# A change to a kernel

A Trainium2 kernel in Tile. Each change is traced through the code before it is run; then its result is given, and at the end why.

## The inputs

From the reference program:

~~~python
kernel_name = 'mk_adj_preln_d1_adj_256_c98efe'
def setup_inputs(seed: int = 0):
    np.random.seed(seed)
    _w = jnp.asarray
    def _rec_inputs():
        import jax
        import jax.numpy as jnp
        _gk = jax.random.key(seed)
        x = 7.22e-05 + 1 * jax.random.normal(jax.random.fold_in(_gk, 1), (32, 512, 256), jnp.float32)
        _w = (1.0 + jnp.arange(512, dtype=jnp.float32)) ** -0.5
        _w = _w / _w.mean()
        _pij = jnp.clip(0.0625 * _w[:, None] * _w[None, :], 0.0, 1.0)
        _a = jax.random.uniform(jax.random.fold_in(_gk, 2), (32, 512, 512)) < _pij
        _a = jnp.logical_or(_a, jnp.swapaxes(_a, -1, -2))
        _a = jnp.logical_or(_a, jnp.eye(512, dtype=bool))
        _af = _a.astype(jnp.float32)
        adj = _af
        return x, adj
    x, adj = _rec_inputs()
    def _L0_gnn_setup():
        import jax, jax.numpy as jnp
        import numpy as np
        from jax import lax
        DIM = 256
        EPS = 1e-05
        def _bn(h, g, b, m, v):
            scale = g / jnp.sqrt(v + EPS)
            return h * scale[None, :, None] + (b - m * scale)[None, :, None]
        def _conv1d(h, w, pad):
            return lax.conv_general_dilated(h, w, window_strides=(1,), padding=[(pad, pad)], dimension_numbers=('NCH', 'OIH', 'NCH'))
        key = jax.random.key(seed)
        ks = jax.random.split(key, 16)
        bs, n, d = (16, 2048, DIM)
        s = 0.05
        return {'x': jax.random.normal(ks[0], (bs, n, d), jnp.float32), 'mask': jnp.ones((bs, n, n), jnp.float32), 'w_se': jax.random.normal(ks[1], (3, d), jnp.float32) * s, 'b_se': jnp.zeros((3,), jnp.float32), 'conv1_w': jax.random.normal(ks[2], (d, d, 1), jnp.float32) * s, 'bn1_g': jnp.ones((d,), jnp.float32), 'bn1_b': jnp.zeros((d,), jnp.float32), 'bn1_m': jnp.zeros((d,), jnp.float32), 'bn1_v': jnp.ones((d,), jnp.float32), 'conv2_w': jax.random.normal(ks[3], (d, d, 17), jnp.float32) * s, 'bn2_g': jnp.ones((d,), jnp.float32), 'bn2_b': jnp.zeros((d,), jnp.float32), 'bn2_m': jnp.zeros((d,), jnp.float32), 'bn2_v': jnp.ones((d,), jnp.float32), 'w_msg': jax.random.normal(ks[4], (d, d), jnp.float32) * s, 'b_msg': jnp.zeros((d,), jnp.float32), 'w_ih': jax.random.normal(ks[5], (3 * d, 2 * d), jnp.float32) * s, 'b_ih': jnp.zeros((3 * d,), jnp.float32), 'w_hh': jax.random.normal(ks[6], (3 * d, d), jnp.float32) * s, 'b_hh': jnp.zeros((3 * d,), jnp.float32)}
    _L0_gnn_all = _L0_gnn_setup()
    _L0_gnn_in = {k: v for k, v in _L0_gnn_all.items() if k in ('w_se', 'b_se', 'conv1_w', 'bn1_g', 'bn1_b', 'bn1_m', 'bn1_v', 'conv2_w', 'bn2_g', 'bn2_b', 'bn2_m', 'bn2_v', 'w_msg', 'b_msg', 'w_ih', 'b_ih', 'w_hh', 'b_hh', )}
    del _L0_gnn_all
    return {
        "x": x,
        "adj": adj,
        "L0_gnn_w_se": _L0_gnn_in["w_se"],
        "L0_gnn_b_se": _L0_gnn_in["b_se"],
        "L0_gnn_conv1_w": _L0_gnn_in["conv1_w"],
        "L0_gnn_bn1_g": _L0_gnn_in["bn1_g"],
        "L0_gnn_bn1_b": _L0_gnn_in["bn1_b"],
        "L0_gnn_bn1_m": _L0_gnn_in["bn1_m"],
        "L0_gnn_bn1_v": _L0_gnn_in["bn1_v"],
        "L0_gnn_conv2_w": _L0_gnn_in["conv2_w"],
        "L0_gnn_bn2_g": _L0_gnn_in["bn2_g"],
        "L0_gnn_bn2_b": _L0_gnn_in["bn2_b"],
        "L0_gnn_bn2_m": _L0_gnn_in["bn2_m"],
        "L0_gnn_bn2_v": _L0_gnn_in["bn2_v"],
        "L0_gnn_w_msg": _L0_gnn_in["w_msg"],
        "L0_gnn_b_msg": _L0_gnn_in["b_msg"],
        "L0_gnn_w_ih": _L0_gnn_in["w_ih"],
        "L0_gnn_b_ih": _L0_gnn_in["b_ih"],
        "L0_gnn_w_hh": _L0_gnn_in["w_hh"],
        "L0_gnn_b_hh": _L0_gnn_in["b_hh"],
    }
~~~

## The kernel

This version passes the check below. Parts that the changes do not touch are left out, as marked.

~~~python
from contextlib import ExitStack
import concourse.bass as bass
import concourse.tile as tile
from concourse import mybir
from concourse.masks import make_identity
from concourse._compat import with_exitstack
F32 = mybir.dt.float32
AF = mybir.ActivationFunctionType
ALU = mybir.AluOpType
PSUM = bass.MemoryType.PSUM
P = 128
EPS = 1e-5
# ... lines 13 to 19 left out
_COL = {}
_NCOL = 0
# ... lines 22 to 25 left out
G = 4
U = 29
Q = 18
STARTS = (0, 116, 252, 388, 523, 658, 793, 928)
NG = len(STARTS) - 1
UG = max(j - i for i, j in zip(STARTS, STARTS[1:]))
PER = (STARTS[-1] - STARTS[1]) / (NG - 1) / U
TURNED = 8
LEAD = 9
# ... lines 35 to 39 left out
def kernel_body(
# ... lines 41 to 51 left out
    w_ih: bass.AP,
    w_hh: bass.AP,
    out: bass.AP,
):
    nc = tc.nc
    B, N, D = x.shape
    NT = N // P
    ND = D // P
    NH, NZ, RV = ND * UG, 2 * ND * UG, ND * (UG + 1)
# ... lines 61 to 105 stand in the diff
            matmul(ps, lhsT, rhs, start=(i == 0), stop=(i == len(pairs) - 1))
    def bank():
        return gps.tile([P, N], F32, name="ps_g")
    LATER = []
    def later(t, f):
        LATER.append((t, f))
        LATER.sort(key=lambda e: e[0])
    def settle():
        while LATER:
# ... lines 115 to 121 stand in the diff
        STORES.append(run)
        later(t, run)
    def settle_stores():
        while STORES:
# ... lines 126 to 132 stand in the diff
    ND_ = {(b, d): dram.tile([P, N], F32, name=f"nd{b}_{d}") for b in range(B) for d in range(ND)}
    begun = told = 0
    def fetch(b, xs=None):
# ... lines 136 to 172 stand in the diff
        dve.tensor_tensor(XC[b], XC[b], HB[b], op=ALU.add)
        RES[b] = 1e9
        def relu():
            act.activation(XC[b], XC[b], AF.Relu)
            RES[b] = act.free + LAG
        later(dve.free + 0.3, relu)
    def load_sums(b, d):
# ... lines 180 to 209 stand in the diff
        sh = const.tile([P, ND], F32, name=f"{name}_shift")
        rs = front.tile([P, ND], F32, name="bn_rs", bufs=1)
        rsqrt(rs, v)
        dve.tensor_tensor(sc, g, rs, op=ALU.mult)
        t = front.tile([P, ND], F32, name="bn_t", bufs=1)
        dve.tensor_tensor(t, m, sc, op=ALU.mult)
        dve.tensor_tensor(sh, bb, t, op=ALU.subtract)
        return sc, sh
    h1 = const.tile([P, Q * RV], F32)
    def input_of(g):
        return h1[:, : Q * sizes(g)[3]].rearrange("p (q i v) -> p q i v", q=Q, i=ND)
    def zeros(g):
        at = input_of(g)
# ... lines 223 to 231 stand in the diff
            self.masks, self.asked = {}, 0
# ... lines 233 to 241 stand in the diff
            for k in range(self.asked, min(self.asked + more, NT * B)):
                b, c = k // NT, k % NT
# ... lines 244 to 253 stand in the diff
                self.asked = k + 1
    gr = Graphs()
    def norm(b):
        xs = XS[b]
        st = front.tile([P, NT, 6], F32, name="st")
        mv = front.tile([P, NT, 2], F32, name="mv")
        rstd = front.tile([P, NT], F32, name="rstd")
        shift = front.tile([P, NT], F32, name="shift")
        step = NT // 2 if b == 0 else NT
# ... lines 263 to 269 left out
        for c0 in range(0, NT, step):
# ... lines 271 to 275 left out
            for c in range(c0, c0 + step):
                act.activation(
                    xs[:, c, :], xs[:, c, :], AF.Identity if b < TURNED else AF.Relu,
                    bias=shift[:, c : c + 1], scale=rstd[:, c : c + 1],
                )
                if c % 2:
                    yield act.free + LAG
    def norm_some(b):
        if now < NORM_AT[b]:
            return False
        NORM_AT[b] = next(NORMS[b], NORM_AT[b])
        if NORMS[b].gi_frame is None:
            del NORMS[b]
        return True
    def norm_t(b, d):
        xn = XS[b]
        if d == 0:
            settle_stores()
            HT[b] = front.tile([P, ND, N], F32, name="hT", bufs=2)
        ps = bank()
# ... lines 296 to 301 left out
    def conv1(g, b, o):
        hT = HT[b] if g == 0 else HR[b]
        v0, at = U * b - STARTS[g], input_of(g)
        first, last = max(0, -v0), min(U, sizes(g)[0] - v0)
        n0 = Q * first - LEAD if first else 0
        n1 = Q * last + LEAD if last < U else N
        ps = bank()
# ... lines 309 to 317 left out
        for q, v, k, n in parts:
            src = bass.AP(ps.tensor, ps.offset + n - n0, [ps.ap[0], (1, LEAD), (Q, k)])
# ... lines 320 to 328 left out
    def fives(src, n, rv, new, again=None):
        flat = src.rearrange("p q e -> p (q e)")
        def get(k, some=n):
            return src[:, k : k + 3 * some - 2 : 3, :]
# ... lines 333 to 385 left out
    WD = [dram.tile([P, 3, ND, D], F32, name=f"wd{n}") for n in range(25)]
    def taps_of(get, new, inplace):
        t = new()
        dve.scalar_tensor_tensor(t, get(1), 2.0, get(0), op0=ALU.mult, op1=ALU.add)
        dve.scalar_tensor_tensor(t, get(2), 4.0, t, op0=ALU.mult, op1=ALU.add)
# ... lines 391 to 394 left out
        dve.tensor_tensor(t, get(0), get(1), op=ALU.subtract)
        dve.tensor_tensor(t, t, get(2), op=ALU.add)
        yield t
        s = t if inplace else new()
        dve.scalar_tensor_tensor(s, get(1), 2.0, t, op0=ALU.mult, op1=ALU.add)
        yield s
    WS, W_AT = [], []
    RING = 6
# ... lines 403 to 405 left out
    def new_w():
        nonlocal taken
        taken += 1
        return cv.tile([P, ND, D], F32, name="w", bufs=RING)
    def weights_first():
# ... lines 411 to 418 left out
        for j1 in ORDER:
# ... lines 420 to 431 left out
            for j2 in ORDER:
                gg = []
                for i in range(ND):
                    gg.append(next(inner[i]))
                    yield 0.0
                yield dve.free + 0.1
                W_BASE.append(taken)
                w = [new_w(), new_w()]
                for k in range(2):
                    for i in range(ND):
# ... lines 442 to 448 stand in the diff
    def weights_again():
        for m in range(25, 25 * NG):
            W_BASE.append(taken)
            w = {}
            for k in (1,) if m % 25 == LONE else (2, 0, 1):
# ... lines 454 to 462 stand in the diff
            pass
    thirds = set()
    def third_weight(m):
        if m in thirds or m % 25 == LONE:
            return
# ... lines 468 to 474 stand in the diff
    sums_at = 0.0
    read = 0
    def sum_all(to=1e9):
        nonlocal summed_to
        while SUMS and summed_to < to:
            summed_to += 1
            SUMS.pop(0)[1]()
    def summed(g):
        nonlocal read
        y = None
        _, nh, nz, _ = sizes(g)
        def columns(name, **more):
            return cv.tile([P, NZ], F32, name=name, **more)[:, :nz]
        def add(dst, a, b, op=ALU.add):
            SUMS.append((sums_at, lambda: dve.tensor_tensor(dst, a, b, op=op)))
# ... lines 490 to 493 left out
        def more(dst, a, k, b, op=ALU.add):
# ... lines 495 to 497 left out
        def both(dst, ps):
# ... lines 499 to 501 left out
            else:
                for k, half in enumerate(ps):
                    n = half.shape[-1]
                    act.activation(dst[:, k * n : (k + 1) * n], half, AF.Copy)
                    if k == 0:
                        bank_at = act.free + LAG
# ... lines 508 to 552 left out
    EVAC, PARTS = [], []
    def batches(g):
        return range(STARTS[g] // U, (STARTS[g + 1] - 1) // U + 1)
    def evacuate():
# ... lines 557 to 560 left out
        nu, nh, _, _ = sizes(g)
        v0 = U * b - STARTS[g]
        first, last = max(0, -v0), min(U, nu - v0)
        c = o * nu + v0 + first
        ys = y.rearrange("p e f (h n) -> p (e f) h n", h=2)
        if g == 0 and b < 2:
            if o == 0:
                XC[b] = late.tile([P, ND, N], F32, name="xconv", bufs=2)
            full = N // Q
            for dst, src in (
                (XC[b][:, o, : Q * full].rearrange("p (u h k) -> p k h u", h=2, k=9), ys[:, :, :, c : c + full]),
                (XC[b][:, o, Q * full :], ys[:, : N - Q * full, 0, c + full]),
            ):
                act.activation(
# ... lines 575 to 581 stand in the diff
            part.rearrange("p (u h k) -> p k h u", h=2, k=9),
# ... lines 583 to 594 stand in the diff
    XC, XC_AT, RES, evacuated = {}, {}, {}, {}
    X2, X_AT, XD = [], [], {}
    at_product = 0
    wide = in_product = exp_waits = False
    pair = None
    freed, made, made_at, bank_at = -1, 0, 0.0, 0.0
# ... lines 601 to 603 left out
    xs = all_operands()
    def operand_some():
# ... lines 606 to 608 left out
        if len(X2) == 25 * (made - 1) and now < made_at:
            return False
        got = next(xs)
        if got is not None:
            X2.append(got)
            X_AT.append(dve.free + LAG)
            if len(X2) % 25 == 21:
                freed = len(X2) // 25
        return True
    prepare, prepare_at = weights_first(), 26.0
    def prepare_some():
        nonlocal prepare_at
        if len(WS) >= 25 or len(WS) >= at_product + 3 or now < prepare_at:
            return False
        prepare_at = next(prepare)
        return True
    def convolution():
        nonlocal at_product, cps, wide, in_product, pair
        def product(ps, *terms, clear=(True, True)):
            for o in range(ND):
                pairs = [
                    (w[k][:, i, o * P : (o + 1) * P], t[:, at + i * (nu + 1) : at + i * (nu + 1) + nu])
                    for k, t, at in terms
# ... lines 632 to 639 left out
        done = None
        def hand():
            nonlocal done, in_product
            in_product = False
            if done is not None:
                got, done = done, None
                sums.send(got)
        for g in range(NG):
            sums = summed(g)
            next(sums)
# ... lines 650 to 656 stand in the diff
            for n in range(25):
                at_product = m = 25 * g + n
                if n == 6:
                    yield lambda: not EVAC
                load_weights(W_BASE[m] if m < len(W_BASE) else taken)
                if m == 24:
                    yield lambda: len(WS) >= 25
                if late is None and len(WS) >= 25:
                    late_pools()
                yield lambda: len(X2) > m and len(WS) > m
                if 25 <= m + 1 < 50 and W_AT[m + 1] <= now:
                    third_weight(m + 1)
                for k in (m, m + 1):
                    if 25 <= k < len(X2) and k not in XD and k % 25 != LONE:
                        XD[k] = ends(X2[k], sizes(k // 25)[3])
                        X_AT[k] = dve.free + LAG
                yield max(X_AT[m], W_AT[m], bank_at if g > 0 else 0.0)
                if exp_waits:
                    yield lambda: not exp_waits
                    yield bank_at
# ... lines 677 to 701 left out
                WS[m] = X2[m] = None
                done = ps if g > 0 else [ps]
                if g > 0:
                    later(now + 0.3, hand)
                at_product = m + 1
                yield now
                if g > 0:
                    yield lambda: done is None
            hand()
# ... lines 711 to 721 stand in the diff
            for k in range(2)
        ]
    wih = whh = wsum = tsum = None
    def weight_sums():
        for k, w in enumerate((whh, wih)):
            a11, a12 = w[:, 0, :D], w[:, 1, :D]
            a21, a22 = w[:, 0, D : 2 * D], w[:, 1, D : 2 * D]
            s1, s2, s4 = (wsum[:, k, j, :] for j in range(3))
            dve.tensor_tensor(s1, a21, a22, op=ALU.add)
# ... lines 731 to 733 left out
    OPEN, NEW, NEW_DONE, NEW_B, MIXED = 0, [], [], [FIRST_FAST], [0, 0]
    UPDATED, LEFT = [0, 0], [0]
    T_AT, T_STEP = {}, {}
    sums_free = [FIRST_FAST, FIRST_FAST]
    def data_sums(b):
        step = T_STEP.get(b, 0)
# ... lines 740 to 759 left out
        ps = bank()[:, : D + 3]
# ... lines 761 to 766 left out
    def factors():
        aug, augl = gr.aug, gr.augl
# ... lines 769 to 776 left out
    def factors_t():
        settle_stores()
        ps = bank()
        turn(ps[:, :P], gr.augl.rearrange("p c k -> p (c k)"))
        act.activation(gr.left, ps[:, :P], AF.Copy)
        ps = bank()
        for c in range(NT):
# ... lines 784 to 790 stand in the diff
        else:
            extra = pair[1]
# ... lines 793 to 803 stand in the diff
        if (b, c) not in gr.masks:
            gr.ask(NT * b + c + 1 - gr.asked)
        if b < TURNED:
            m, ps = gr.masks.pop((b, c)), bank()
            for k in range(NT):
                turn(ps[:, k * P : (k + 1) * P], m[:, k * P : (k + 1) * P])
            part = at[:, :, c * P : (c + 1) * P]
            dve.tensor_tensor(part, ps.rearrange("p (k n) -> p k n", k=NT), part, op=ALU.mult)
# ... lines 812 to 817 left out
    def gather(b, msg, at, d):
        ps = bank()
        matmul_sum(ps, [(msg[:, c, d * P : (d + 1) * P], at[:, c, :]) for c in range(NT)])
        sums = gr.right if d == 0 else at[:, 0, :]
        act.activation(sums, ps, AF.Copy)
        store_at(act.free + 0.4, ND_[b, d], sums)
    XB = x.rearrange("b (k i) d -> b i k d", i=32)
    OB = out.rearrange("b (k i) d -> b i k d", i=32)
# ... lines 826 to 832 stand in the diff
    def load_res(b, o):
        if (b, o) not in XR:
            XR[b, o] = late.tile([P, Q * U], F32, name="part", bufs=2)[:, :N]
            blocks(XR[b, o], XB[b], o)
    def begin(b):
        nonlocal begun, turning
        if b >= TURNED:
# ... lines 840 to 851 stand in the diff
            for o in range(ND):
                dve.transpose(HT[b][:, o, :], xb[:, o, :])
# ... lines 854 to 860 stand in the diff
            return
        if b == 2:
            yield lambda: told > 0
        yield lambda: b not in NORMS
# ... lines 865 to 870 stand in the diff
                if b < 2 or b >= G:
                    load(b + (G if b < 2 else 2))
            yield now
# ... lines 874 to 879 stand in the diff
            yield now
        HT.pop(b, None)
    def graph(b):
        nonlocal told, exp_waits
# ... lines 884 to 900 stand in the diff
        settle_stores()
        at = front.tile([P, NT, N], F32, name="at", bufs=1)
        if in_product:
            exp_waits = True
            yield lambda: not in_product
            yield bank_at
# ... lines 907 to 918 stand in the diff
            yield now
    def gates(b):
        nonlocal gating, OPEN
# ... lines 922 to 935 stand in the diff
            return slice(g * D + o * P, g * D + (o + 1) * P)
        def products(ps, o, g, ks, then=None, of=None, clear=True):
            sources = ((whh, 0), (wih, 0), (wih, ND))
            of = of or ks
            for k in ks:
                w, at = sources[k]
# ... lines 942 to 953 left out
        def mix_next(r, ps_n, z, o, s):
            MIXED[0] += 1
            act.activation(
                r[:, s], ps_n[:, s], AF.Tanh,
                bias=vec[:, _COL["b_ih"] + 2 * ND + o : _COL["b_ih"] + 2 * ND + o + 1],
# ... lines 959 to 981 left out
        def mix_ahead(z, o):
            load_res(b, o)
            y = XR[b, o]
            zh = late.tile([P, Q * U], F32, name="part", bufs=2)[:, :N]
            turned = late.tile([P, N], F32, name="o_sb", bufs=1)
            dve.scalar_tensor_tensor(zh, z, 1.0, hT[:, o, :], op0=ALU.add, op1=ALU.mult)
            dve.tensor_scalar(z, z, -0.5, 0.5, op0=ALU.mult, op1=ALU.add)
            dve.transpose(turned, zh)
            dve.scalar_tensor_tensor(y, turned, 0.5, y, op0=ALU.mult, op1=ALU.add)
        def store(y, o, s):
            for g in range(P // 32):
                at = slice(32 * g, 32 * g + 32)
# ... lines 994 to 1006 stand in the diff
            yield now
            hidden, at, then, last = NEW_DONE[0]
            hidden()
            if at() == 0.0:
                settle()
                hidden()
            yield at()
# ... lines 1014 to 1264 left out
        for n, some in sorted(first, key=lambda e: e[0]):
# ... lines 1266 to 1273 left out
        for _ in range(3):
# ... lines 1275 to 1294 left out
    def all_begins():
        for b in range(G, B):
            yield lambda: b in XS and not rows_wait
            yield from begin(b)
    rows_wait = turning = False
    def all_rows():
        nonlocal rows_wait
        for b in range(G):
            yield from begin(b)
            yield act.free + LAG
            yield from rows(0, b)
        for g in range(1, NG):
            for b in batches(g):
                yield lambda: (
                    freed >= g - 1 and begun > b and not turning and at_product >= 25 * g - 4
                )
# ... lines 1311 to 1319 stand in the diff
                rows_wait = b + 1 in HR
    def all_gates():
        yield lambda: late is not None
        for b in range(B):
            yield from gates(b)
    streams = {
        "rows": (all_rows(), 1e9, -2.0),
# ... lines 1327 to 1329 left out
        "gates": (all_gates(), 31.25 * PER, 1.8),
    }
    clock = {name: at for name, (_, _, at) in streams.items()}
# ... lines 1333 to 1338 stand in the diff
        NORM_AT[0] = next(NORMS[0], -1.0)
        if NORM_AT[0] < 0.0:
            del NORMS[0]
    bn1_sc, bn1_sh = bn_affine("bn1")
    bn2_sc, bn2_sh = bn_affine("bn2")
    brz = const.tile([P, 2 * ND], F32)
    dve.tensor_tensor(
        brz, vec[:, _COL["b_ih"] : _COL["b_ih"] + 2 * ND], vec[:, _COL["b_hh"] : _COL["b_hh"] + 2 * ND],
        op=ALU.add,
    )
    dve.tensor_scalar(brz, brz, 0.5, None, op0=ALU.mult)
    bn = const.tile([P, ND], F32)
    dve.tensor_scalar(
        bn, vec[:, _COL["b_hh"] + 2 * ND : _COL["b_hh"] + 3 * ND], 0.5, None, op0=ALU.mult
    )
    NORM_AT[0] = act.free + LAG
    load(1)
    spare = cv.tile([P, 9 * NZ], F32, name="y")
# ... lines 1357 to 1369 stand in the diff
        able = [k for k in names if ready[k] <= now]
        if not able:
            now += 0.25
            assert now < 1e4
            waits += 1
            if waits % 4 == 3 and not HB:
# ... lines 1376 to 1393 left out
_OUT = ((32, 512, 256), "float32")
# ... lines 1395 to 1399 left out
def kernel(**inputs):
# ... lines 1401 to 1405 left out
    given = {k: _np.asarray(v) for k, v in inputs.items()}
# ... lines 1407 to 1422 left out
    for name, a in sent.items():
        a = _np.ascontiguousarray(a)
        arrays[f"in_{name}_dram"] = a
        args.append(nc.dram_tensor(f"in_{name}_dram", a.shape, _mybir.dt.from_np(a.dtype), kind="ExternalInput").ap())
    shape, dtype = _OUT
    args.append(nc.dram_tensor("out_0_dram", shape, _mybir.dt.from_np(_np.dtype(dtype)), kind="ExternalOutput").ap())
# ... lines 1429 to 1432 left out
~~~

## The check

Each version is built for the chip and then run in the instruction-level simulator with its race detector on. The run must end, and the outputs must be finite and agree with the reference within bounds. A version can fail by a data race, a semaphore race, a deadlock, NaN or inf, wrong values, a read of memory that it has not written, or a refusal by the build. The simulator fills memory that was never written with NaN and refuses most reads of bytes that still belong to an earlier tile. Tile gives a tile its slot at its first write; tiles of one tag take their slots in the order in which the code first writes them, while other ready work may be reordered; a deadlock over slots is found when the kernel is built. The race detector takes semaphore waits and drains, with what follows from them, as order. Queue order serves between TensorE's matmuls and transposes, except in the row-tile case below; on another engine it does not order a compute instruction's write after an earlier compute instruction's read, whatever the distance. It also counts as data races, when nothing orders them, two engines on one PSUM bank and 32-partition quadrant, reads included; two matmuls from different row tiles of one tiling mode into one bank and quadrant; and two Pool instructions in which different Q7 cores both read or both write the same 16 partitions, the cores being counted from each operand's start partition. A wait on an engine's compute instruction covers its earlier compute instructions. Most reads of SBUF or PSUM bytes last written under another tensor's name are refused, padding included.

## Change 1, to the kernel above

~~~diff
--- before.py
+++ after.py
@@ -61,45 +61,154 @@
     def sizes(g):
         nu = STARTS[g + 1] - STARTS[g]
         return nu, ND * nu, 2 * ND * nu, ND * (nu + 1)
-    const = ctx.enter_context(tc.tile_pool(name="const", bufs=1))
-    front = ctx.enter_context(tc.tile_pool(name="front", bufs=2))
-    cv = ctx.enter_context(tc.tile_pool(name="cv", bufs=1))
-    dram = ctx.enter_context(tc.tile_pool(name="dram", bufs=1, space=bass.MemoryType.DRAM))
-    acc = ctx.enter_context(tc.tile_pool(name="acc", bufs=3, space=PSUM))
-    gps = ctx.enter_context(tc.tile_pool(name="gps", bufs=3, space=PSUM))
+    now = 0.0
+    LAG = 0.17
+    HAND = 0.04
+    MADE, BORN = {}, {}
+    def region(a):
+        step = a.ap[0][0]
+        size = 1 + sum((c - 1) * s for s, c in a.ap[1:])
+        if a.tensor.name in ON_DRAM or step == 0:
+            return 0, 1, a.offset, a.offset + size + step * (a.ap[0][1] - 1)
+        p, f = divmod(a.offset, step)
+        return p, p + a.ap[0][1], f, f + size
+    def met(name, r):
+        for k, end in MADE.get(name, {}).items():
+            if k[0] < r[1] and r[0] < k[1] and k[2] < r[3] and r[2] < k[3]:
+                yield k, end
+    def released(name):
+        return max([BORN.get(name, 0.0), *MADE.get(name, {}).values()])
+    def done(*tiles):
+        at = 0.0
+        for a in tiles:
+            for k, end in met(a.tensor.name, region(a)):
+                if k[4]:
+                    at = max(at, end + HAND)
+        return at
+    def after(who, outs, ins):
+        at = 0.0
+        for a in ins:
+            for k, end in met(a.tensor.name, region(a)):
+                if k[4]:
+                    at = max(at, end if k[5] == who else end + HAND)
+        for a in outs:
+            at = max(at, BORN.get(a.tensor.name, 0.0))
+            for k, end in met(a.tensor.name, region(a)):
+                if k[5] != who:
+                    at = max(at, end + HAND)
+        return at
+    GONE = {}
+    def note(who, outs, ins, end):
+        for a in [*outs, *ins]:
+            if a.tensor.name in GONE: print('LATE USE of', a.tensor.name, 'gone at', GONE[a.tensor.name], 'now', now, who, [o.tensor.name for o in outs]); import traceback; traceback.print_stack(limit=5); GONE.clear()
+        for a in ins:
+            MADE.setdefault(a.tensor.name, {})[(*region(a), False, who)] = end
+        for a in outs:
+            r, known = region(a), MADE.setdefault(a.tensor.name, {})
+            for k, _ in list(met(a.tensor.name, r)):
+                if r[0] <= k[0] and k[1] <= r[1] and r[2] <= k[2] and k[3] <= r[3]:
+                    del known[k]
+            known[(*r, True, who)] = end
+    class Pool:
+        def __init__(self, pool, bufs, on_dram=False):
+            self.pool, self.bufs, self.on_dram, self.rings = pool, bufs, on_dram, {}
+        def tile(self, shape, dtype, **more):
+            t = self.pool.tile(shape, dtype, **more)
+            if self.on_dram:
+                ON_DRAM.add(t.tensor.name)
+            elif "name" in more:
+                ring = self.rings.setdefault(more["name"], [])
+                n = more.get("bufs", self.bufs)
+                if len(ring) >= n:
+                    GONE[ring[-n]] = now
+                    BORN[t.tensor.name] = released(ring[-n]) + HAND
+                ring.append(t.tensor.name)
+            return t
+        def free(self, name, bufs=None):
+            ring, n = self.rings.get(name, []), bufs or self.bufs
+            return released(ring[-n]) + HAND if len(ring) >= n else 0.0
+    ON_DRAM = set()
+    def pool_of(where, name, bufs, **more):
+        pool = where.enter_context(tc.tile_pool(name=name, bufs=bufs, **more))
+        return Pool(pool, bufs, more.get("space") == bass.MemoryType.DRAM)
+    const = pool_of(ctx, "const", 1)
+    front = pool_of(ctx, "front", 2)
+    cv = pool_of(ctx, "cv", 1)
+    dram = pool_of(ctx, "dram", 1, space=bass.MemoryType.DRAM)
+    acc = pool_of(ctx, "acc", 3, space=PSUM)
+    gps = pool_of(ctx, "gps", 3, space=PSUM)
     first_ctx = ExitStack()
-    cps = first_ctx.enter_context(tc.tile_pool(name="cps", bufs=2, space=PSUM))
+    cps = pool_of(first_ctx, "cps", 2, space=PSUM)
     ctx.enter_context(tc.manual_schedule())
     late = None
-    now = 5.0
-    LAG = 0.6
     def elements(t):
         n = 1
         for k in t.shape[1:]:
             n *= k
         return n
+    FLOW, LANES = [], {}
     class Engine:
-        def __init__(self, engine, fixed, each):
-            self.engine, self.fixed, self.each, self.free = engine, fixed, each, 0.0
-        def behind(self, other):
-            self.free = max(self.free, other.free + 0.1)
-        def __getattr__(self, name):
+        def __init__(self, name, engine, fixed, each, tail):
+            self.name, self.engine, self.free = name, engine, 0.9
+            self.fixed, self.each, self.tail = fixed, each, tail
+        def dma_start(self, dst, src, **more):
+            run = 4 * min(dst.ap[-1][1], src.ap[-1][1])
+            name = "P" if self.name == "POOL" else "H"
+            lanes = LANES.setdefault(name, [0.0] * 8)
+            at = max(self.free, after("DMA", [dst], [src]), lanes[0])
+            if name == "P":
+                issue = 1.1 if run < 512 else 0.78 if run == 1024 else 0.55
+            else:
+                issue = 0.53 if run < 512 else 0.43 if run == 1024 else 0.37
+            self.free = at + issue
+            rate = 150e3 if run < 512 else 330e3
+            flow = (self.free + 1.85, 4 * elements(dst) * dst.shape[0] / rate)
+            FLOW.append(flow)
+            FLOW.sort()
+            del FLOW[:-96]
+            end = 0.0
+            for arrives, cost in FLOW:
+                end = max(end, arrives) + cost
+                if (arrives, cost) == flow:
+                    break
+            lanes.pop(0)
+            lanes.append(end)
+            note("DMA", [dst], [src], end)
+            self.engine.dma_start(dst, src, **more)
+            return end
+        def __getattr__(self, op):
             def issue(*tiles, **more):
-                size = max(elements(t) for t in tiles if hasattr(t, "shape"))
-                self.free = max(self.free, now) + self.fixed + self.each * size
-                getattr(self.engine, name)(*tiles, **more)
+                some = [t for t in tiles if hasattr(t, "ap")]
+                given = [v for k, v in more.items() if k in ("bias", "scale") and hasattr(v, "ap")]
+                at = max(self.free, after(self.name, some[:1], some[1:] + given))
+                wide = some[0].ap[-1][0] > 8 and self.name == "ACT"
+                each = self.each * (2.2 if wide else 1.0)
+                self.free = at + self.fixed + each * max(elements(t) for t in some) + 0.1 * len(given)
+                note(self.name, some[:1], some[1:] + given, self.free + self.tail)
+                getattr(self.engine, op)(*tiles, **more)
             return issue
-    dve, act = Engine(nc.vector, 0.12, 0.00108), Engine(nc.scalar, 0.16, 0.0009)
+    dve, act = Engine("DVE", nc.vector, 0.066, 0.00106, 0.085), Engine("ACT", nc.scalar, 0.05, 0.00087, 0.12)
+    pool, sp = Engine("POOL", nc.gpsimd, 1.1, 0.0003, 0.0), Engine("SP", nc.sync, 0.0, 0.0, 0.0)
+    narrow = False
+    def on_pe(out, ins, took):
+        nonlocal now
+        now = max(now, after("PE", [out], ins)) + took
+        note("PE", [out], ins, now + 0.163)
     def matmul(ps, lhsT, rhs, **more):
-        nonlocal now
-        now += max(0.223, 0.005 + elements(ps) / 600.0)
+        nonlocal narrow
+        few = lhsT.shape[0] < 32
+        on_pe(ps, [lhsT, rhs], (0.2675 if few else max(0.2145, 0.005 + elements(ps) / 600.0)) + 0.1 * (few != narrow))
+        narrow = few
         nc.tensor.matmul(ps, lhsT, rhs, **more)
     def turn(ps, a):
-        nonlocal now
-        now += 0.11
+        nonlocal narrow
+        on_pe(ps, [a], 0.11 + 0.1 * narrow)
+        narrow = False
         nc.tensor.transpose(ps, a, ident)
     def keep_warm(n):
+        nonlocal now
         for _ in range(n):
+            now += 0.11
             nc.tensor.transpose(unused[:, :P], ident, ident)
     def matmul_sum(ps, pairs):
         for i, (lhsT, rhs) in enumerate(pairs):
@@ -115,7 +224,7 @@
             LATER.pop(0)[1]()
     STORES = []
     def store_at(t, dst, src):
-        todo = [lambda: nc.gpsimd.dma_start(dst, src)]
+        todo = [lambda: pool.dma_start(dst, src)]
         def run():
             if todo:
                 todo.pop()()
@@ -126,7 +235,6 @@
             STORES.pop(0)()
     XS, HT, HB, HR, HR_AT, HG, XN, XR = {}, {}, {}, {}, {}, {}, {}, {}
     NORMS, NORM_AT = {}, {}
-    ARRIVES = (0.0, 7.0, 11.0, 13.0)
     HD = {b: dram.tile([P, ND, N], F32, name=f"hd{b}") for b in range(B)}
     XD_ = {b: dram.tile([N, D], F32, name=f"xd{b}") for b in range(TURNED, B)}
     CD = {b: dram.tile([P, ND, N], F32, name=f"cd{b}") for b in range(B)}
@@ -136,37 +244,37 @@
         XS[b] = front.tile([P, NT, D], F32, name="x_sb", bufs=2) if xs is None else xs
         step = NT // 2 if b == 0 else NT
         for c in range(0, NT, step):
-            nc.sync.dma_start(
+            sp.dma_start(
                 XS[b][:, c : c + step], x[b].rearrange("(c p) d -> p c d", p=P)[:, c : c + step]
             )
     def load(b, xs=None):
         if b not in XS:
             fetch(b, xs)
         NORMS[b] = norm(b)
-        NORM_AT[b] = max(now + 7.0, 50.0) if b >= G else ARRIVES[b]
+        NORM_AT[b] = done(XS[b])
     def load_row(b):
         if b not in HR:
             settle_stores()
             HR[b] = front.tile([P, ND, N], F32, name="hT", bufs=2)
-            nc.sync.dma_start(HR[b], HD[b])
-            HR_AT[b] = now + 8.0
+            sp.dma_start(HR[b], HD[b])
+            HR_AT[b] = done(HR[b])
     def load_graph(b):
         if b < B and b not in HG and begun > b:
             settle_stores()
             HG[b] = front.tile([P, ND, N], F32, name="hTg", bufs=1)
-            nc.sync.dma_start(HG[b], HD[b])
+            sp.dma_start(HG[b], HD[b])
     def load_gates(b):
         if b >= B or b in HB:
             return
         settle_stores()
         HB[b] = late.tile([P, ND, N], F32, name="hTb", bufs=2)
-        nc.sync.dma_start(HB[b], HD[b])
-        HB_AT[b] = now + 8.0
+        sp.dma_start(HB[b], HD[b])
+        HB_AT[b] = done(HB[b])
     def load_conv(b):
         if b < B and b not in XC and evacuated.get(b, 1e9) <= now:
             XC[b] = late.tile([P, ND, N], F32, name="xconv", bufs=2)
-            nc.sync.dma_start(XC[b], CD[b])
-            XC_AT[b] = now + 7.0
+            sp.dma_start(XC[b], CD[b])
+            XC_AT[b] = done(XC[b])
     def residual(b):
         if b not in XC or b in RES or now < max(XC_AT.get(b, 1e9), HB_AT.get(b, 1e9)):
             return
@@ -180,30 +288,30 @@
         if b < B and (b, d) not in XN:
             settle_stores()
             XN[b, d] = late.tile([P, N], F32, name="xnb", bufs=2)
-            nc.sync.dma_start(XN[b, d], ND_[b, d])
-            XN_AT[b] = now + 6.0
+            sp.dma_start(XN[b, d], ND_[b, d])
+            XN_AT[b] = max(XN_AT.get(b, 0.0), done(XN[b, d]))
     fetch(0)
     fetch(1)
     vec = const.tile([P, _NCOL], F32)
-    nc.sync.dma_start(vec, vecs)
+    sp.dma_start(vec, vecs)
     w1 = const.tile([P, ND, D], F32)
-    nc.sync.dma_start(w1, conv1_w)
+    sp.dma_start(w1, conv1_w)
     prep_ctx = ExitStack()
-    prep = prep_ctx.enter_context(tc.tile_pool(name="prep", bufs=1))
+    prep = pool_of(prep_ctx, "prep", 1)
     wraw = prep.tile([P, ND, 2, 3, 3, D], F32)
-    nc.gpsimd.memset(wraw[:, :, 0, 0, 0, :], 0.0)
+    pool.memset(wraw[:, :, 0, 0, 0, :], 0.0)
     wflat = wraw.rearrange("p i a b c o -> p i (a b c) o")
     wmsg = const.tile([P, ND, D + 3], F32)
     bmsg = const.tile([P, D + 3], F32)
     ident = const.tile([P, P], F32)
     make_identity(nc, ident)
     mhalf = const.tile([P, 4], F32)
-    nc.gpsimd.memset(mhalf, -0.5)
+    pool.memset(mhalf, -0.5)
     def rsqrt(dst, var):
         n = dst.shape[-1]
         t = front.tile([P, 4], F32, name="veps")
         dve.tensor_scalar(t[:, :n], var, EPS, None, op0=ALU.add)
-        nc.gpsimd.tensor_tensor(dst, t[:, :n], mhalf[:, :n], op=ALU.pow)
+        pool.tensor_tensor(dst, t[:, :n], mhalf[:, :n], op=ALU.pow)
     def bn_affine(name):
         g, bb, m, v = (vec[:, _COL[f"{name}_{k}"] : _COL[f"{name}_{k}"] + ND] for k in "gbmv")
         sc = const.tile([P, ND], F32, name=f"{name}_scale")
@@ -223,9 +331,9 @@
         for b in range(B + 1):
             v = U * b - STARTS[g]
             if 0 <= v <= sizes(g)[0]:
-                nc.gpsimd.memset(at[:, : Q if v == sizes(g)[0] else LEAD, :, v : v + 1], 0.0)
+                pool.memset(at[:, : Q if v == sizes(g)[0] else LEAD, :, v : v + 1], 0.0)
                 if v > 0:
-                    nc.gpsimd.memset(at[:, Q - 1 : Q, :, v - 1 : v], 0.0)
+                    pool.memset(at[:, Q - 1 : Q, :, v - 1 : v], 0.0)
     zeros(0)
     class Graphs:
         def __init__(self):
@@ -233,9 +341,9 @@
             self.aug = front.tile([P, NT, 5], F32, name="aug", bufs=1)
             self.augr = front.tile([P, NT, 4, 32], F32, name="augr", bufs=1)
             self.augl = front.tile([P, NT, 32], F32, name="augl", bufs=1)
-            nc.gpsimd.memset(self.aug, 1.0)
-            nc.gpsimd.memset(self.augr, 0.0)
-            nc.gpsimd.memset(self.augl, -1.0)
+            pool.memset(self.aug, 1.0)
+            pool.memset(self.augr, 0.0)
+            pool.memset(self.augl, -1.0)
             self.left = front.tile([P, P], F32, name="left", bufs=1)
             self.right = front.tile([P, N], F32, name="right", bufs=1)
         def ask(self, more):
@@ -244,10 +352,10 @@
                 m = self.masks[b, c] = front.tile([P, N], F32, name="m_sb", bufs=4)
                 rows = adj[b].rearrange("(k i) m -> i k m", i=32)
                 if b < TURNED:
-                    nc.sync.dma_start(m, adj[b, c * P : (c + 1) * P, :])
+                    sp.dma_start(m, adj[b, c * P : (c + 1) * P, :])
                 for g in range(P // 32 if b >= TURNED else 0):
                     at = c * P + 32 * g
-                    nc.sync.dma_start(
+                    sp.dma_start(
                         m[32 * g : 32 * g + 32, :].rearrange("i (k j) -> i k j", j=32),
                         rows[:, :, at : at + 32],
                     )
@@ -442,7 +550,7 @@
                         act.activation(
                             w[k][:, i, :], gg[i][:, k, :], AF.Copy, scale=GSCALE[j1] * GSCALE[j2]
                         )
-                    nc.scalar.dma_start(WD[len(WS)][:, k], w[k])
+                    act.dma_start(WD[len(WS)][:, k], w[k])
                 WS.append(w)
                 W_AT.append(act.free + LAG)
                 yield 0.0
@@ -454,9 +562,9 @@
                 yield
                 w[k] = new_w()
                 if k < 2 or m >= 50:
-                    nc.sync.dma_start(w[k], WD[m % 25][:, k])
+                    sp.dma_start(w[k], WD[m % 25][:, k])
             WS.append(w)
-            W_AT.append(now + 7.0)
+            W_AT.append(done(*(w.values() if isinstance(w, dict) else [w])))
     again = weights_again()
     def load_weights(done):
         while len(WS) >= 25 and taken < done + RING and next(again, 0) is None:
@@ -468,7 +576,7 @@
         thirds.add(m)
         w = WS[m]
         dve.tensor_tensor(w[2], w[0], w[1], op=ALU.add)
-        later(dve.free + 0.4, lambda: nc.gpsimd.dma_start(WD[m % 25][:, 2], w[2]))
+        later(dve.free + 0.4, lambda: pool.dma_start(WD[m % 25][:, 2], w[2]))
         W_AT[m] = dve.free + LAG
     SUMS = []
     summed_to = 0
@@ -575,7 +683,7 @@
                     dst, src, AF.Identity, bias=bn2_sh[:, o : o + 1], scale=bn2_sc[:, o : o + 1]
                 )
             if o == ND - 1:
-                evacuated[b] = XC_AT[b] = act.free + 0.7 + LAG
+                evacuated[b] = XC_AT[b] = act.free + LAG
             return True
         part = late.tile([P, Q * U], F32, name="part", bufs=2)[:, : Q * (last - first)]
         act.activation(
@@ -583,12 +691,14 @@
             ys[:, :, :, c : c + last - first],
             AF.Identity, bias=bn2_sh[:, o : o + 1], scale=bn2_sc[:, o : o + 1],
         )
-        act.free += 0.7
-        PARTS.append(act.free + 5.0)
+        PARTS.append(1e9)
+        mine = len(PARTS) - 1
         n0, n1 = Q * first, min(Q * last, N)
-        later(act.free + 0.4, lambda: nc.gpsimd.dma_start(CD[b][:, o, n0:n1], part[:, : n1 - n0]))
-        if o == ND - 1 and last == U:
-            evacuated[b] = PARTS[-1]
+        def leaves():
+            PARTS[mine] = pool.dma_start(CD[b][:, o, n0:n1], part[:, : n1 - n0])
+            if o == ND - 1 and last == U:
+                evacuated[b] = PARTS[mine]
+        later(act.free + 0.2, leaves)
         return True
     AHEAD, SOON = 3, -1
     HB_AT, XN_AT, gating = {}, {}, 0
@@ -650,7 +760,7 @@
             nu, nh, nz, rv = sizes(g)
             if g == 1:
                 first_ctx.close()
-                cps = ctx.enter_context(tc.tile_pool(name="cps2", bufs=1, space=PSUM))
+                cps = pool_of(ctx, "cps2", 1, space=PSUM)
                 pair = [cps.tile([P, N], F32, name=f"ps_c{k}") for k in range(2)]
                 matmul(pair[1][:, :NH], ident, h1[:, :NH], start=True, stop=True)
                 wide = True
@@ -711,11 +821,11 @@
     def late_pools():
         nonlocal late, wih, whh, wsum, tsum
         prep_ctx.close()
-        late = ctx.enter_context(tc.tile_pool(name="late", bufs=1))
+        late = pool_of(ctx, "late", 1)
         whh = late.tile([P, ND, 3 * D], F32, name="whh")
         wih = late.tile([P, 2 * ND, 3 * D], F32, name="wih")
-        nc.sync.dma_start(whh, w_hh)
-        nc.sync.dma_start(wih, w_ih)
+        sp.dma_start(whh, w_hh)
+        sp.dma_start(wih, w_ih)
         wsum = late.tile([P, 2, 3, D], F32, name="wsum")
         tsum = [
             [late.tile([P, n, HALF], F32, name=f"t{k}_{j}") for j, n in enumerate((2, 1, 1))]
@@ -784,7 +894,7 @@
             turn(ps[:, c * P : (c + 1) * P], gr.augr[:, c].rearrange("p r k -> p (r k)"))
         act.activation(gr.right, ps, AF.Copy)
     def kernel_exp(at):
-        nonlocal now, bank_at, exp_waits
+        nonlocal exp_waits
         exp_waits = False
         if not wide:
             extra = acc.tile([P, N], F32, name="ps_acc")
@@ -793,11 +903,10 @@
         pss = [extra, bank(), bank(), bank()]
         for c in range(NT):
             k = slice(32 * c, 32 * c + 5)
-            nc.tensor.matmul(
+            matmul(
                 pss[c], gr.left[k, :], gr.right[k, :], start=True, stop=True,
                 tile_position=(32 * c, 0),
             )
-        now += 1.15
         for c in range(NT):
             act.activation(at[:, c, :], pss[c], AF.Exp)
     def masked(b, at, c):
@@ -826,7 +935,7 @@
     def blocks(t, rows, o):
         for g in range(P // 32):
             at = o * P + 32 * g
-            nc.sync.dma_start(
+            sp.dma_start(
                 t[32 * g : 32 * g + 32, :].rearrange("i (k j) -> i k j", j=32),
                 rows[:, :, at : at + 32],
             )
@@ -840,12 +949,12 @@
             yield lambda: b not in NORMS
             yield NORM_AT[b]
             xs = XS.pop(b)
-            nc.gpsimd.dma_start(XD_[b].rearrange("(c p) d -> p c d", p=P), xs)
-            yield now + 7.0
+            pool.dma_start(XD_[b].rearrange("(c p) d -> p c d", p=P), xs)
+            yield done(XD_[b])
             xb = xs.rearrange("p c d -> p (c d)").rearrange("p (o n) -> p o n", o=ND)
             for o in range(ND):
                 blocks(xb[:, o, :], XD_[b].rearrange("(k i) d -> i k d", i=32), o)
-            yield now + 8.0
+            yield max(done(xb), front.free("hT", 2))
             settle_stores()
             HT[b] = front.tile([P, ND, N], F32, name="hT", bufs=2)
             turning = True
@@ -854,7 +963,7 @@
                 if o < ND - 1:
                     yield dve.free
             yield dve.free + 0.4
-            nc.gpsimd.dma_start(HD[b], HT[b])
+            pool.dma_start(HD[b], HT[b])
             begun, turning = b + 1, False
             if b + 2 < B:
                 later(now + 2.0, lambda: load(b + 2))
@@ -865,6 +974,7 @@
         yield NORM_AT[b]
         turning = True
         for d in range(ND):
+            yield gps.free("ps_g")
             norm_t(b, d)
             if d == ND - 1:
                 begun, turning = b + 1, False
@@ -874,6 +984,7 @@
     def rows(g, b):
         nonlocal made, made_at
         for o in range(ND):
+            yield gps.free("ps_g")
             conv1(g, b, o)
             if o == ND - 1 and b == batches(g)[-1]:
                 made, made_at = g + 1, act.free + LAG
@@ -884,17 +995,16 @@
         yield lambda: begun > b
         if b == 0:
             HG[0] = HT[0]
-            yield act.free + LAG
         elif b not in HG:
             load_graph(b)
-            yield now + 9.0
+        yield done(HG[b])
         msg = front.tile([P, NT, D], F32, name="msg", bufs=1)
         for c in range(NT):
+            yield gps.free("ps_g")
             messages(b, msg, c)
-            yield now
         told = b + 1
         factors()
-        yield dve.free + LAG
+        yield max(dve.free + LAG, gps.free("ps_g"))
         load_graph(b + 1)
         factors_t()
         yield act.free + LAG
@@ -907,12 +1017,15 @@
         kernel_exp(at)
         yield act.free + 0.3
         for n in range(NT):
+            if (b, n) in gr.masks:
+                yield done(gr.masks[b, n])
             masked(b, at, n)
             if n < NT - 1:
                 yield dve.free - 0.2
         settle()
         yield dve.free + LAG
         for d in range(ND):
+            yield gps.free("ps_g")
             gather(b, msg, at, d)
             if d == 0 and b >= TURNED:
                 gr.ask(1)
@@ -922,14 +1035,13 @@
         load_gates(b)
         gating = b
         if b < B - 1:
-            nc.sync.dma_start(out[b], x[b])
+            sp.dma_start(out[b], x[b])
         else:
-            nc.sync.dma_start(out[b][:, :P], x[b][:, :P])
+            sp.dma_start(out[b][:, :P], x[b][:, :P])
         if not NEW:
             load_sums(b, 0)
             load_sums(b, 1)
-        if b == 0:
-            yield now + 8.0
+        yield HB_AT[b]
         hT = HB[b]
         x_in = []
         def cols(o, g):
@@ -994,13 +1106,13 @@
                 dst = OB[b][:, s.start // 32 : s.stop // 32, o * P + 32 * g : o * P + 32 * g + 32]
                 src = y[at, s].rearrange("i (k j) -> i k j", j=32)
                 if is_last(o):
-                    (nc.scalar if g % 2 else nc.sync).dma_start(dst, src)
+                    (act if g % 2 else sp).dma_start(dst, src)
                 else:
-                    nc.gpsimd.dma_start(dst, src, accum_op=ALU.add)
+                    pool.dma_start(dst, src, accum_op=ALU.add)
         fast = FIRST_FAST <= b < B - PLAIN
         if b == B - PLAIN:
             for w, at in ((whh, w_hh), (wih, w_ih)):
-                nc.sync.dma_start(w[:, 0, D : 2 * D], at[:, 0, D : 2 * D])
+                sp.dma_start(w[:, 0, D : 2 * D], at[:, 0, D : 2 * D])
         def some_new(n):
             if not NEW:
                 return
@@ -1311,9 +1423,10 @@
                 if b == batches(g)[0]:
                     zeros(g)
                 rows_wait = True
+                yield front.free("hT", 2) - 0.5
                 load_row(b)
                 if b + 1 in batches(g) and b + 1 < begun:
-                    later(now + 2.5, lambda b=b: load_row(b + 1))
+                    later(max(now + 2.5, front.free("hT", 2) - 0.5), lambda b=b: load_row(b + 1))
                 yield HR_AT[b]
                 yield from rows(g, b)
                 del HR[b]
@@ -1333,6 +1446,7 @@
     ready = {name: 0.0 for name in streams}
     hold = {name: None for name in streams}
     unused, waits = acc.tile([P, N], F32, name="ps_acc"), 0
+    now = max(5.0, done(ident))
     keep_warm(16)
     load(0)
     while 0 in NORMS:
@@ -1357,13 +1471,13 @@
     for b in (2, 3):
         at = (b - 2) * NT * D
         load(b, spare[:, at : at + NT * D].rearrange("p (c d) -> p c d", d=D))
-    nc.sync.dma_start(wmsg[:, :, :D], w_msg)
-    nc.sync.dma_start(wmsg[:, :, D:], w_se)
-    nc.sync.dma_start(bmsg[:, :D], b_msg.to_broadcast([P, D]))
-    nc.sync.dma_start(bmsg[:, D:], b_se.rearrange("k o -> o k").to_broadcast([P, 3]))
+    sp.dma_start(wmsg[:, :, :D], w_msg)
+    sp.dma_start(wmsg[:, :, D:], w_se)
+    sp.dma_start(bmsg[:, :D], b_msg.to_broadcast([P, D]))
+    sp.dma_start(bmsg[:, D:], b_se.rearrange("k o -> o k").to_broadcast([P, 3]))
     for c in range(ND):
         for k0, k1 in ((0, 9), (9, TAPS)):
-            nc.sync.dma_start(wflat[:, c, k0 + 1 : k1 + 1, :], conv2_w[:, c, k0:k1, :])
+            sp.dma_start(wflat[:, c, k0 + 1 : k1 + 1, :], conv2_w[:, c, k0:k1, :])
     gr.ask(4)
     while streams:
         names = [k for k in streams if hold[k] is None or hold[k]()]
~~~

### Trace

1. Hunks in the diff's order.
 - Lines 61 on: bookkeeping (`region`, `met`, `done`, `after`, `note`, `GONE`), a Python class `Pool` wrapped round every tile pool, `pool_of`, and a new cost model in `Engine` with wrappers `pool` and `sp`. `matmul`, `turn` and `keep_warm` now count time from recorded accesses.
 - Stores, loads and memsets: `nc.gpsimd`, `nc.sync` and `nc.scalar` become `pool`, `sp` and `act`. Arrival times come from `done(...)`.
 - const/prep block: `vec`, `w1`, `wraw`, `wmsg`, `bmsg`, `ident`, `mhalf` now come through the wrapper.
 - `evacuate`: the `part` store runs in `leaves`, which sets `PARTS[mine]` and `evacuated[b]`.
 - `late_pools`, `cps2`: wrapped pools.
 - `kernel_exp`: four matmuls go through `matmul(...)` with `tile_position`; `now += 1.15` goes.
 - Streams `begin`, `rows`, `graph`, `gates`, `all_rows`: new yield times based on `gps.free("ps_g")`, `front.free("hT", 2)` and `done`.
 - Start: `now = max(5.0, done(ident))`; the constant loads go through `sp`.

2. Name scopes first. Is `done` shadowed where it is called as a function? `convolution` has its own `done = None`, and `hand` declares it nonlocal there. The call sites `load`, `load_row`, `weights_again` and `graph` are siblings of `convolution`, so they see the function. `load_weights(done)` has a parameter of that name but calls `next(again, 0)`, whose generator body resolves `done` in `kernel_body`. `pool` inside `pool_of` is a local and the outer `pool` is the engine wrapper. In `issue`, `wide` is a local. The printed lines show no clash.

3. Does the wrapped engine still emit the same operations? `issue` ends with `getattr(self.engine, op)(*tiles, **more)`, and `dma_start` ends with `self.engine.dma_start(dst, src, **more)`, so `accum_op=ALU.add` still reaches Pool. Queues are kept: Sync to `sp`, GpSimd to `pool`, Scalar to `act`. For `memset(wraw[...], 0.0)` the list `some` holds one access pattern and the float is skipped. `to_broadcast` sources have step 0, which `region` handles. This part changes no operand's legality.

4. `kernel_exp`: `matmul(pss[c], gr.left[k, :], gr.right[k, :], start=True, stop=True, tile_position=(32 * c, 0))`. The wrapper passes `**more`, so `tile_position` reaches `nc.tensor.matmul`. `lhsT.shape[0]` is 5, so `few` is true and only the clock differs. The four row tiles write `extra` and three `bank()` tiles, which are four separate PSUM tiles. Row tiles therefore do not meet in one bank.

5. `evacuate`: can `part` be overwritten before its store leaves? The store is still a DMA reading the `part` tile, and Tile tracks that read, so the slot is released only after it. `PARTS.append(1e9)` is replaced when `leaves` runs from `LATER`. No unordered access follows from the printed lines; how the omitted lines use `PARTS` is not visible.

6. Now the wrapper's allocation line itself:
 `t = self.pool.tile(shape, dtype, **more)`.
 Tile documents that a tile without a tag takes the name of the variable it is assigned to, and that tiles of one tag share the pool's `bufs` slots. Before the change the calls read `vec = const.tile([P, _NCOL], F32)`, `w1 = const.tile(...)`, `ident = const.tile(...)`, with one variable each and hence one tag each.
 After it, the real `tile` call stands in `Pool.tile`, and the variable assigned there is always `t`.
 Which calls pass neither name nor tag? In `const`: `vec`, `w1`, `wmsg`, `bmsg`, `ident`, `mhalf`, `h1`, `brz`, `bn`. In `prep`: `wraw` alone. The other printed calls carry `name=`, including those that assign into a subscript or return directly, which agrees with the bare ones relying on the variable.
 Could the wrapper hand on a name? `**more` is empty for these, and the `elif "name" in more` branch only does bookkeeping after the allocation. Nothing restores a name.

7. Consequence in `const`, with `bufs=1`: nine tiles share the one slot of tag `t`, sized to the largest. First writes in code order:
 - `sp.dma_start(vec, vecs)` takes the slot;
 - `sp.dma_start(w1, conv1_w)` needs the slot next;
 - then `make_identity(nc, ident)`, then `pool.memset(mhalf, -0.5)`, then `h1` through `zeros(0)`, later `brz` and `bn`, then `wmsg` and `bmsg`.
 The slot passes from `vec` to `w1` only once every accessor of `vec` is done.

8. Who are `vec`'s accessors? `bn_affine` reads `vec[:, _COL[...]]`; `brz` is made by `dve.tensor_tensor(brz, vec[...], vec[...])`; `bn` likewise. Late in the run, `mix_next` reads `bias=vec[:, _COL["b_ih"] + 2 * ND + o ...]`, for each graph up to the last.
 So the write of `w1` waits for the last Tanh of the gates.
 Does that Tanh need something that waits behind `w1`? `brz` is a shorter path: its instruction reads `vec` and writes `brz`. `brz` needs the slot that `vec` still holds, and `vec` cannot be released before that very instruction has read it. The instruction waits on itself.
 `bn` has the same form. `rsqrt`, called from `bn_affine`, reads `mhalf`, whose memset also stands behind `vec` in the tag's order, while the following `dve.tensor_tensor(sh, bb, t, ...)` reads `vec`.

9. Could the scheduler reorder out of it? Tiles of one tag are first written in code order, and `ctx.enter_context(tc.manual_schedule())` is still in force. Even in a free order, `brz` and `vec` are live in the same instruction and cannot share one slot. The cycle holds on every schedule.

10. Is it rather a space refusal? Sharing a slot shrinks `const`, so space is not the limit. Is it stale data? Tile makes the later write wait for release and does not overwrite, so the form is a wait with no end, found when the kernel is built.

11. Remaining places, briefly. `GONE` with its `print('LATE USE of', ...)` only prints and clears; it watches named rings alone, so it would not report the `const` sharing. The yields with `front.free("hT", 2)` change the order in which `hT` tiles are first written; whether that order is safe depends on stream code left out in part. It would come after the const cycle in any case.

12. Weighing. Steps 2 to 5 closed on the printed lines. Step 8 gives a circular wait that is certain if the default tag is taken at the immediate call, as documented. The remaining doubt is whether the name lookup could see past the wrapper to the outer variable. The forecast is a slot deadlock at build, in pool `const` on the shared tag `t`.

Verdict before the run: it deadlocks (chance of passing: 10 in 100).

### Result

The version deadlocked.

~~~text
DeadlockException: Deadlock detected!
Tile t_236 (needed by I-237, InstDMACopy from kernel.py::177) is waiting for a slot of tag 't' (without tag= or offset=, a tile's tag is its name) of pool 'const' (bufs=1); all of that tag's slots are held by t_234.
If the tiles on a line above must be live at the same time, raise bufs= for their tag or give some of them another tag.
  line 1543, in kernel: with _tile.TileContext(nc) as tc:
~~~

## Trying a fix

Steps 6 to 8 found this fault. The message's tag 't' of pool 'const' (bufs=1) is step 6's wrapper variable; t_234, the holder, is `vec`, and t_236, wanted by I-237, is `w1`. Each unnamed call must pass its old variable name, `wraw` in `prep` included.

~~~diff
--- before.py
+++ after.py
@@ -293,18 +293,18 @@
     fetch(0)
     fetch(1)
-    vec = const.tile([P, _NCOL], F32)
+    vec = const.tile([P, _NCOL], F32, name="vec")
     sp.dma_start(vec, vecs)
-    w1 = const.tile([P, ND, D], F32)
+    w1 = const.tile([P, ND, D], F32, name="w1")
     sp.dma_start(w1, conv1_w)
     prep_ctx = ExitStack()
     prep = pool_of(prep_ctx, "prep", 1)
-    wraw = prep.tile([P, ND, 2, 3, 3, D], F32)
+    wraw = prep.tile([P, ND, 2, 3, 3, D], F32, name="wraw")
     pool.memset(wraw[:, :, 0, 0, 0, :], 0.0)
     wflat = wraw.rearrange("p i a b c o -> p i (a b c) o")
-    wmsg = const.tile([P, ND, D + 3], F32)
-    bmsg = const.tile([P, D + 3], F32)
-    ident = const.tile([P, P], F32)
+    wmsg = const.tile([P, ND, D + 3], F32, name="wmsg")
+    bmsg = const.tile([P, D + 3], F32, name="bmsg")
+    ident = const.tile([P, P], F32, name="ident")
     make_identity(nc, ident)
-    mhalf = const.tile([P, 4], F32)
+    mhalf = const.tile([P, 4], F32, name="mhalf")
     pool.memset(mhalf, -0.5)
     def rsqrt(dst, var):
@@ -324,5 +324,5 @@
         dve.tensor_tensor(sh, bb, t, op=ALU.subtract)
         return sc, sh
-    h1 = const.tile([P, Q * RV], F32)
+    h1 = const.tile([P, Q * RV], F32, name="h1")
     def input_of(g):
         return h1[:, : Q * sizes(g)[3]].rearrange("p (q i v) -> p q i v", q=Q, i=ND)
@@ -1456,5 +1456,5 @@
     bn1_sc, bn1_sh = bn_affine("bn1")
     bn2_sc, bn2_sh = bn_affine("bn2")
-    brz = const.tile([P, 2 * ND], F32)
+    brz = const.tile([P, 2 * ND], F32, name="brz")
     dve.tensor_tensor(
         brz, vec[:, _COL["b_ih"] : _COL["b_ih"] + 2 * ND], vec[:, _COL["b_hh"] : _COL["b_hh"] + 2 * ND],
@@ -1462,5 +1462,5 @@
     )
     dve.tensor_scalar(brz, brz, 0.5, None, op0=ALU.mult)
-    bn = const.tile([P, ND], F32)
+    bn = const.tile([P, ND], F32, name="bn")
     dve.tensor_scalar(
         bn, vec[:, _COL["b_hh"] + 2 * ND : _COL["b_hh"] + 3 * ND], 0.5, None, op0=ALU.mult
~~~

Each constant gets its own tag again, so `w1` no longer waits for `vec`, and `brz` and `bn` can be written while `vec` is read. The const pool returns to the size that the passing version held. What remains is risk from the new stream times: a changed order of first writes of `hT` or `part` could hide a second deadlock, and left-out lines may hold further unnamed tiles. Chance of passing: 71 in 100.

The patched version passed the check.

The run confirms that separate tags end the deadlock and that the rest of the change passes; the patched version was not run on a chip. The patch cures the fault for the check and gives up no part of the change. "Each unnamed call must pass its old variable name, `wraw` in `prep` included" is too strong: any distinct names would do, and `wraw` is the only unnamed tile printed in its pool. The forecast's further unnamed tiles were a guess at left-out lines.

## Why change 1 failed

The deciding rule is the language's default: a tile without a name, tag or `offset=` takes as its tag the name of the variable that the `tile` call is assigned to, and tiles of one tag share its `bufs` slots, the pool's where the calls pass no `bufs=`. Before the change, each unnamed call in `const` stood beside its own variable, so every constant had a slot for the whole run, even with `bufs=1`.

On a chip. The build stops while the instructions are being ordered, so no program exists and nothing reaches a chip.

The trace in hindsight. One detail of step 1 is false: `keep_warm` does not count time from recorded accesses, but adds a fixed `now += 0.11` for each transpose; nothing in the result rests on it. Step 6 decided the case, and steps 7 and 8 hold. The result settles step 12's doubt whether the name lookup sees past the wrapper: it does not. Steps 5 and 11 rested partly on left-out lines (use of `PARTS`, stream code); the patched version passed with the new stream times in place. Step 8's self-wait on `brz` is sound, though the build reported an earlier wait.

To carry over. When a wrapper is put round a tile pool's `tile` call and assigns its result to a variable, as `t = self.pool.tile(...)` does here, check every call that passes no name, tag or `offset=`: the default tag becomes the wrapper's own variable, so distinct tiles of one pool begin to share slots.
